# Token-routing index construction spread over Vector, GpSimd and Scalar engines, with a two-plane payload matmul, split index semaphores and extra PE warm-up matmuls

A Trainium2 kernel in raw Bass, reviewed for correctness before it was run.

## The reference

~~~python
import numpy as np
import jax
import jax.numpy as jnp
def _softmax(x, axis=-1):
    return jax.nn.softmax(x, axis=axis)
def _gelu(x):
    return jax.nn.gelu(x, approximate=True)
def _silu(x):
    return jax.nn.silu(x)
def _sigmoid(x):
    return jax.nn.sigmoid(x)
def _layernorm(x, axis=-1, eps=1e-05):
    m = jnp.mean(x, axis=axis, keepdims=True)
    v = jnp.var(x, axis=axis, keepdims=True)
    return (x - m) / jnp.sqrt(v + eps)
def _scatter_add(tgt, idx, src, axis=0):
    return tgt.at[idx].add(src)
def _segment_sum(src, seg, n):
    return jax.ops.segment_sum(src, seg, n)
kernel_name = 'mk_adaln_d1_jaxref_r8_98c7db'
def setup_inputs(seed: int=0):
    np.random.seed(seed)
    _w = jnp.asarray
    def _L0_attn_setup():
        import jax, jax.numpy as jnp
        import numpy as np
        DIM = 128
        HEADS = 16
        HEAD_DIM = DIM // HEADS
        COLLAPSE_THRESHOLD = 0.27
        SHARPNESS = 15.0
        LN_EPS = 1e-05
        NORM_EPS = 1e-12
        def _layernorm(x, gamma, beta):
            mu = jnp.mean(x, axis=-1, keepdims=True)
            var = jnp.mean(jnp.square(x - mu), axis=-1, keepdims=True)
            return (x - mu) * jax.lax.rsqrt(var + LN_EPS) * gamma + beta
        def _l2_normalize(x):
            n = jnp.sqrt(jnp.sum(jnp.square(x), axis=-1, keepdims=True))
            return x / jnp.maximum(n, NORM_EPS)
        key = jax.random.key(seed)
        ks = jax.random.split(key, 9)
        B, T = (2, 256)
        s = 1.0 / np.sqrt(DIM)
        sh = 1.0 / np.sqrt(HEAD_DIM)
        return {'x': jax.random.normal(ks[0], (B, T, DIM), dtype=jnp.float32), 'w_q': jax.random.normal(ks[1], (DIM, DIM), dtype=jnp.float32) * s, 'w_k': jax.random.normal(ks[2], (DIM, DIM), dtype=jnp.float32) * s, 'w_v': jax.random.normal(ks[3], (DIM, DIM), dtype=jnp.float32) * s, 'g_q': jax.random.normal(ks[4], (HEAD_DIM,), dtype=jnp.float32) * sh, 'g_k': jax.random.normal(ks[5], (HEAD_DIM,), dtype=jnp.float32) * sh, 'w_o': jax.random.normal(ks[6], (DIM, DIM), dtype=jnp.float32) * s, 'b_o': jnp.zeros((DIM,), dtype=jnp.float32), 'gamma': jnp.ones((DIM,), dtype=jnp.float32), 'beta': jnp.zeros((DIM,), dtype=jnp.float32)}
    _L0_attn_in = _L0_attn_setup()
    def _L0_ffn_setup():
        import jax, jax.numpy as jnp
        import numpy as np
        D, F, E, K = (128, 344, 8, 2)
        key = jax.random.key(seed)
        k0, k1, k2, k3, k4 = jax.random.split(key, 5)
        s = 0.02
        x = jax.random.normal(k0, (2, 64, D), jnp.float32)
        Ws = jax.random.normal(k1, (D, E), jnp.float32) * s
        bs = jnp.zeros((E,), jnp.float32)
        Wg = jax.random.normal(k2, (E, D, F), jnp.float32) * s
        Wu = jax.random.normal(k3, (E, D, F), jnp.float32) * s
        Wd = jax.random.normal(k4, (E, F, D), jnp.float32) * s
        return {'x': x, 'Ws': Ws, 'bs': bs, 'Wg': Wg, 'Wu': Wu, 'Wd': Wd}
    _L0_ffn_in = _L0_ffn_setup()
    _L0_c = _w((lambda *s: np.random.randn(*s).astype(np.float32) * 0.05)(4, 128))
    _L0_wmod = _w((lambda *s: np.random.randn(*s).astype(np.float32) * 0.05)(128, 6 * 128) * 128 ** (-0.5))
    _d = {'L0_attn_x': _L0_attn_in['x'], 'L0_attn_w_q': _L0_attn_in['w_q'], 'L0_attn_w_k': _L0_attn_in['w_k'], 'L0_attn_w_v': _L0_attn_in['w_v'], 'L0_attn_g_q': _L0_attn_in['g_q'], 'L0_attn_g_k': _L0_attn_in['g_k'], 'L0_attn_w_o': _L0_attn_in['w_o'], 'L0_attn_b_o': _L0_attn_in['b_o'], 'L0_attn_gamma': _L0_attn_in['gamma'], 'L0_attn_beta': _L0_attn_in['beta'], 'L0_ffn_Ws': _L0_ffn_in['Ws'], 'L0_ffn_bs': _L0_ffn_in['bs'], 'L0_ffn_Wg': _L0_ffn_in['Wg'], 'L0_ffn_Wu': _L0_ffn_in['Wu'], 'L0_ffn_Wd': _L0_ffn_in['Wd'], 'L0_c': _L0_c, 'L0_wmod': _L0_wmod}
    _x0 = _d['L0_attn_x']
    _d['L0_attn_x'] = jax.random.normal(jax.random.fold_in(jax.random.key(seed), 1), (4, 512, 128), dtype=_x0.dtype)
    del _x0
    return _d
def reference(L0_attn_x, L0_attn_w_q, L0_attn_w_k, L0_attn_w_v, L0_attn_g_q, L0_attn_g_k, L0_attn_w_o, L0_attn_b_o, L0_attn_gamma, L0_attn_beta, L0_ffn_Ws, L0_ffn_bs, L0_ffn_Wg, L0_ffn_Wu, L0_ffn_Wd, L0_c, L0_wmod):
    def _L0_attn_ref(x, w_q, w_k, w_v, g_q, g_k, w_o, b_o, gamma, beta):
        import jax, jax.numpy as jnp
        import numpy as np
        DIM = 128
        HEADS = 16
        HEAD_DIM = DIM // HEADS
        COLLAPSE_THRESHOLD = 0.27
        SHARPNESS = 15.0
        LN_EPS = 1e-05
        NORM_EPS = 1e-12
        def _layernorm(x, gamma, beta):
            mu = jnp.mean(x, axis=-1, keepdims=True)
            var = jnp.mean(jnp.square(x - mu), axis=-1, keepdims=True)
            return (x - mu) * jax.lax.rsqrt(var + LN_EPS) * gamma + beta
        def _l2_normalize(x):
            n = jnp.sqrt(jnp.sum(jnp.square(x), axis=-1, keepdims=True))
            return x / jnp.maximum(n, NORM_EPS)
        B, T, D = x.shape
        x_norm = _layernorm(x, gamma, beta)
        q = (x_norm @ w_q).reshape(B, T, HEADS, HEAD_DIM).transpose(0, 2, 1, 3)
        k = (x_norm @ w_k).reshape(B, T, HEADS, HEAD_DIM).transpose(0, 2, 1, 3)
        v = (x @ w_v).reshape(B, T, HEADS, HEAD_DIM).transpose(0, 2, 1, 3)
        q = _l2_normalize(q)
        k = _l2_normalize(k)
        align = jnp.einsum('bhqd,bhkd->bhqk', q, k)
        resonance = 0.5 + 0.5 * jnp.tanh((align - COLLAPSE_THRESHOLD) * SHARPNESS)
        gate_q = 0.25 + 0.75 * jax.nn.sigmoid(jnp.einsum('bhtd,d->bht', q, g_q))
        gate_k = 0.25 + 0.75 * jax.nn.sigmoid(jnp.einsum('bhtd,d->bht', k, g_k))
        modulation = resonance * gate_q[..., :, None] * gate_k[..., None, :]
        fused = jnp.einsum('bhqk,bhkd->bhqd', modulation, v)
        fused = fused.transpose(0, 2, 1, 3).reshape(B, T, HEADS * HEAD_DIM)
        return fused @ w_o + b_o
    def _L0_ffn_ref(x, Ws, bs, Wg, Wu, Wd):
        import jax, jax.numpy as jnp
        import numpy as np
        D, F, E, K = (128, 344, 8, 2)
        b, n, d = x.shape
        xt = x.reshape(-1, d)
        logits = xt @ Ws + bs
        topk_w, topk_idx = jax.lax.top_k(logits, K)
        topk_w = jax.nn.softmax(topk_w, axis=-1)
        combine = jnp.sum(jax.nn.one_hot(topk_idx, E, dtype=xt.dtype) * topk_w[..., None], axis=1)
        g = jnp.einsum('td,edf->tef', xt, Wg)
        u = jnp.einsum('td,edf->tef', xt, Wu)
        h = jax.nn.silu(g) * u
        y = jnp.einsum('tef,efd->ted', h, Wd)
        out = jnp.einsum('ted,te->td', y, combine)
        return out.reshape(b, n, d)
    x = L0_attn_x
    mod = (_silu(L0_c) @ L0_wmod).reshape(L0_c.shape[0], 6, 1, -1)
    sa, ca, ga, sb, cb, gb = (mod[:, 0], mod[:, 1], mod[:, 2], mod[:, 3], mod[:, 4], mod[:, 5])
    ga = (2 * (ga >= 0) - 1) * jnp.maximum(jnp.abs(ga), 0.25)
    gb = (2 * (gb >= 0) - 1) * jnp.maximum(jnp.abs(gb), 0.25)
    h = _layernorm(x, axis=-1) * (1 + ca) + sa
    x = x + ga * _L0_attn_ref(h, L0_attn_w_q, L0_attn_w_k, L0_attn_w_v, L0_attn_g_q, L0_attn_g_k, L0_attn_w_o, L0_attn_b_o, L0_attn_gamma, L0_attn_beta)
    h = _layernorm(x, axis=-1) * (1 + cb) + sb
    x = x + gb * _L0_ffn_ref(h, L0_ffn_Ws, L0_ffn_bs, L0_ffn_Wg, L0_ffn_Wu, L0_ffn_Wd)
    return x
_drawn_inputs = setup_inputs
def setup_inputs(seed=0):
    import zlib
    import numpy as np
    out = dict(_drawn_inputs(seed))
    spreads = {'L0_attn_b_o': (0.0, 0.587),
     'L0_attn_gamma': (1.0, 0.2),
     'L0_attn_beta': (0.0, 0.1),
     'L0_ffn_bs': (0.0, 0.8)}
    factors = {'L0_ffn_Ws': 8.0, 'L0_ffn_Wg': 8.0, 'L0_ffn_Wu': 8.0, 'L0_ffn_Wd': 8.0}
    for name, (base, spread) in spreads.items():
        noise = np.random.default_rng([zlib.crc32(name.encode()), seed]).standard_normal(out[name].shape)
        drawn = base * np.exp(spread * noise) if base else spread * noise
        out[name] = jnp.asarray(drawn.astype(out[name].dtype))
    for name, factor in factors.items():
        out[name] = (out[name] * factor).astype(out[name].dtype)
    return out
~~~

## The kernel before

This version passed the check below.

Parts that the change does not touch are left out, as marked.

~~~python
from contextlib import ExitStack
import concourse.bass as bass
from concourse import mybir
ALU = mybir.AluOpType
ACT = mybir.ActivationFunctionType
AX_X = mybir.AxisListType.X
F32 = mybir.dt.float32
F32R = mybir.dt.float32r
I32 = mybir.dt.int32
U32 = mybir.dt.uint32
BF16 = mybir.dt.bfloat16
P = 128
HEADS = 16
QUADS = 4
LANES = 4
THRESHOLD = 0.27
SHARPNESS = 15.0
LN_EPS = 1e-5
NORM_EPS = 1e-12
RSQRT_MAGIC = 0x5F3759DF
def adaln_block(nc, x, w_q, w_k, w_v, g_q, g_k, w_o, b_o, gamma, beta, Ws, bs, Wg, Wu, Wd, c, wmod, out):
    B, T, D = x.shape
    HD = D // HEADS
    TT = T // P
    E, _, F = Wg.shape
    FC = -(-F // P)
    FLAST = F - (FC - 1) * P
    NT = B * TT
    TOP = 2
    NK = TOP * NT
    SLOTS = NK + E - 1
    GRING = 7
    AHEAD = GRING - 1
    STEPS = QUADS * TT
    POST_STEPS = (6, 8)
    GATE_STEP, TURN_STEP, OPERAND_STEPS = 8, 9, (12, 13, 14, 15)
    HEAT_FIRST = 20
    HEAT_STEPS = (0, 5, 6, 7, 8, 9, 10, 11, 12, 13, 14, 15)
    FIRST_STEPS = (1, 4, 5)
    MODS_FIRST = 4
    NG = 2 * HEADS
    PROJ = 3 * D + NG
    assert D == P and HD == 8 and T == TT * P and LANES * QUADS == HEADS and TT == 4
    ctx = ExitStack()
    with ctx:
        def sb(name, shape, dt=F32):
            return ctx.enter_context(nc.sbuf_tensor(name, shape, dt))
        def sem(name):
            return ctx.enter_context(nc.semaphore(name))
        tanh = sb("tanh", [P, 4, 2, T])
# ... lines 51 to 86 left out
        h2T = sb("h2T", [P, TT, D])
        lg = sb("lg", [P, NT, E])
        h2rows = nc.dram_tensor("h2rows", (NT * P, D), F32, kind="Internal").ap()
        yrows = nc.dram_tensor("yrows", ((NK + SLOTS) * P, D), F32, kind="Internal").ap()
# ... lines 91 to 110 left out
        QA = sb("QA", [P, QUADS, TT * P], F32R)
        KA = sb("KA", [P, QUADS, TT * P], F32R)
        GQT = sb("GQT", [P, TT * P])
        Cs = sb("Cs", [P, 1])
        fT = sb("fT", [P, TT * P])
        xb = sb("xb", [P, TT, D])
        st2 = sb("st2", [P, TT, 6])
        mv2 = sb("mv2", [P, TT, 2])
        ve2 = sb("ve2", [P, TT])
        rstd2 = sb("rstd2", [P, TT])
        h2 = sb("h2", [P, TT, D])
        tri = sb("tri", [P, P], BF16)
        onesq = sb("onesq", [P, P], BF16)
        iotap = sb("iotap", [P, P], BF16)
        iotas = sb("iotas", [P, SLOTS])
        part1 = sb("part1", [P, 1])
        knum = sb("knum", [P, 2, NK])
        spare = sb("spare", [P, SLOTS])
        top = sb("top", [P, NT, 8])
        topi = sb("topi", [P, NT, 8], U32)
        topf = sb("topf", [P, NT, 8])
        dl = sb("dl", [P, NT])
        th = sb("th", [P, NT])
        w12 = sb("w12", [P, TOP, NT])
        oh = sb("oh", [P, TOP, NT, E])
        pick = sb("pick", [P, NT, E], BF16)
        before = sb("before", [P, NT + 1, E], BF16)
        tot = sb("tot", [P, 4, E])
        toti = sb("toti", [P, E], I32)
        tend = sb("tend", [P, E])
        tbase = sb("tbase", [P, E])
        slot3 = sb("slot3", [P, NT, E])
        slotm = sb("slotm", [P, TOP, NT, E])
        slot = sb("slot", [P, NK])
        sloti = sb("sloti", [P, 3, NK], I32)
        slotf = sb("slotf", [P, 2, NK])
        lo1h = gvz[:].rearrange("p t i j e -> p (t i j e)").bitcast(BF16)[:, 0:NK * P].rearrange(
            "p (n q) -> p n q", q=P)
        hi1h = room[:].rearrange("p a q -> p (a q)").bitcast(BF16)[:, 0:NK * 3 * SLOTS].rearrange(
            "p (n a j) -> p n a j", n=NK, a=3)
        eotc = sb("eotc", [P, SLOTS, E])
        eotf = sb("eotf", [P, SLOTS])
        eot = sb("eot", [P, SLOTS], I32)
        inv = sb("inv", [P, 4, SLOTS])
        gidx = sb("gidx", [P, SLOTS], I32)
        sidx = sb("sidx", [P, SLOTS], I32)
        xg = sb("xg", [P, GRING, D])
        yv = sb("yv", [P, GRING, D])
        turned_hi = QA[:, 0:3].rearrange("p a (k q) -> p a k q", k=FC + 1)
        turned_lo = KA[:, 0:3].rearrange("p a (k q) -> p a k q", k=FC + 1)
        y12 = (room[:].rearrange("p a (t d) -> p (a t) d", d=D),
               gvz[:].rearrange("p t i j e -> p (t i j e)").rearrange("p (n d) -> p n d", d=D))
        S = ctx.enter_context(nc.psum_tensor("S", [P, 2, 2, 512], F32))
        AV = ctx.enter_context(nc.psum_tensor("AV", [P, 512], F32))
        R = ctx.enter_context(nc.psum_tensor("R", [P, 3, 512], F32))
        s_c, s_wm, s_wqkv, s_small, s_bo = sem("s_c"), sem("s_wm"), sem("s_wqkv"), sem("s_small"), sem("s_bo")
# ... lines 167 to 201 left out
        ring_free_act = sem("ring_free_act")
        scores_ready = sem("scores_ready")
        tanh_ready = sem("tanh_ready")
        av_done = sem("av_done")
        fused_ready = sem("fused_ready")
        xb_ready = sem("xb_ready")
        var2_ready = sem("var2_ready")
        rstd2_ready = sem("rstd2_ready")
        h2_ready = sem("h2_ready")
        h2_stored = sem("h2_stored")
        route_in = sem("route_in")
        rank_ready = sem("rank_ready")
        onehot_ready = sem("onehot_ready")
        inv_ready = sem("inv_ready")
        idx_ready = sem("idx_ready")
        gathered = [sem(f"gathered{i}") for i in range(GRING)]
        scattered = [sem(f"scattered{i}") for i in range(GRING)]
        turn_done = sem("turn_done")
        turned_hi_ready = sem("turned_hi_ready")
        turned_lo_ready = sem("turned_lo_ready")
        y_loaded = [sem(f"y_loaded{b}") for b in range(B)]
        y1_ready = sem("y1_ready")
        mix_ready = sem("mix_ready")
        split_ready = sem("split_ready")
        wsplit = sem("wsplit")
        wlo = sem("wlo")
# ... lines 228 to 237 left out
        TURNS = range(-3, SLOTS)
        def turn_parts(m):
            return 0 if m >= 0 else FC, FC + 1 if m + 3 < SLOTS else FC
        def turn_bank(m):
            k0, k1 = turn_parts(m)
            return (AV[:], R[:, 2])[m % 2][:, k0 * P:k1 * P].rearrange("p (k q) -> p k q", q=P)
        assert F <= FC * P and (FC + 1) * P == 512
        xs = x.rearrange("b (p t) d -> p b t d", t=TT)
        outs = out.rearrange("b (p t) d -> p b t d", t=TT)
        NW = 2 * E
        block = ctx.enter_context(nc.Block())
        USE = {}
# ... lines 250 to 255 left out
        def freed(*key):
            mine = by_scalar(key)
            count = sum(1 for k in order[:USE[key] + 1] if by_scalar(k) == mine)
            return (ring_free_act if mine else ring_free), count
        def operand_uses(b, i):
            use("q", b, i)
# ... lines 262 to 303 left out
        def _(sp):
# ... lines 305 to 318 left out
            for n in range(3 * E):
                if n >= 2:
                    sp.wait_ge(wlo, n - 1)
                if n < NW:
                    W = Wg if n < E else Wu
                    sp.dma_start(wraw[:, n % 2, 0:F], W[n % E]).then_inc(s_raw[n % 2], 16)
                else:
                    e = n - NW
                    sp.dma_start(wraw[:, n % 2, 0:(FC - 1) * D],
                                 Wd[e, 0:(FC - 1) * P].rearrange("(k p) d -> p k d", p=P)).then_inc(s_raw[n % 2], 16)
                    sp.dma_start(wraw[0:FLAST, n % 2, (FC - 1) * D:FC * D],
                                 Wd[e, (FC - 1) * P:F]).then_inc(s_raw[n % 2], 16)
            yr_v = yrows[0:NK * P].rearrange("(k b t p) d -> b k p t d", k=TOP, b=B, t=TT)
            for i in range(GRING):
                sp.wait_ge(scattered[i], 16 * len(range(i, SLOTS, GRING)))
            for b in range(B):
                for k in range(TOP):
                    sp.dma_start(y12[k][:, TT * b:TT * (b + 1)], yr_v[b, k]).then_inc(y_loaded[b], 16)
            for b in (0, 1, 2, 3):
# ... lines 338 to 341 left out
        def _(pool):
            g = nc.gpsimd
            chain = [0]
            def link(ins):
                chain[0] += 1
                ins.then_inc(pool_chain, 1)
                pool.wait_ge(pool_chain, chain[0])
            link(g.memset(ident[:], 0.0))
            g.affine_select(out=ident[:], in_=ident[:], compare_op=ALU.not_equal, fill=1.0, base=0,
                            pattern=[[-1, P]], channel_multiplier=1).then_inc(ident_ready, 1)
            g.memset(mhalf[:], -0.5)
            g.memset(warm[:], 1.0).then_inc(warm_ready, 1)
            g.memset(gvz[:], 0.0)
            g.memset(wraw[:], 0.0)
            g.memset(tanh_bias[:], -THRESHOLD * SHARPNESS)
            g.memset(ones[:], 1.0)
            g.memset(onesq[:], 1.0)
            g.memset(before[:, 0], 0.0)
            link(g.memset(tri[:], 1.0))
            g.affine_select(out=tri[:], in_=tri[:], compare_op=ALU.is_gt, fill=0.0, base=0,
                            pattern=[[1, P]], channel_multiplier=-1)
            g.iota(iotap[:], [[1, P]], base=0, channel_multiplier=0, allow_small_or_imprecise_dtypes=True)
            g.iota(iotas[:], [[1, SLOTS]], base=0, channel_multiplier=0, allow_small_or_imprecise_dtypes=True)
            g.iota(part1[:], [[0, 1]], base=1, channel_multiplier=1, allow_small_or_imprecise_dtypes=True)
            g.iota(spare[:], [[P, SLOTS]], base=NK * P + 1, channel_multiplier=1,
                   allow_small_or_imprecise_dtypes=True)
            g.iota(knum[:, 0], [[0, TOP], [1, NT]], base=0, channel_multiplier=0,
                   allow_small_or_imprecise_dtypes=True)
            g.iota(knum[:, 1], [[NT, TOP], [0, NT]], base=0, channel_multiplier=0,
                   allow_small_or_imprecise_dtypes=True)
            g.iota(iota8[:], [[1, E]], base=0, channel_multiplier=0,
                   allow_small_or_imprecise_dtypes=True).then_inc(consts_ready, 1)
            pool.wait_ge(s_wqkv, 48)
            g.tensor_copy(wvp.rearrange("p (j i d) -> p i j d", j=LANES, i=QUADS),
                          wv[:].rearrange("p (i j d) -> p i j d", i=QUADS, j=LANES)).then_inc(wvp_ready, 1)
            def power(dst, src, ready, n):
                pool.wait_ge(ready, n)
                return g.tensor_tensor(dst, src, mhalf[:], ALU.pow)
            def weights(n):
                pool.wait_ge(wsplit, n + 1)
                if n < NW:
                    hi, lo = ((wgh, wgl), (wuh, wul))[n // E]
                    e = n % E
                    g.tensor_tensor(lo[:, e], wraw[:, n % 2, 0:F], hi[:, e].bitcast(F32),
                                    ALU.subtract).then_inc(wlo, 1)
                else:
                    e = n - NW
                    g.tensor_tensor(wd[:, e, :, 1], wraw[:, n % 2].rearrange("p (k d) -> p k d", d=D),
                                    wd[:, e, :, 0].bitcast(F32), ALU.subtract).then_inc(wlo, 1)
            def norm(b, which):
                power(rstd[:], ve[:], var_ready, 2 * b + which + 1).then_inc(rstd_ready, 1)
            def squares(b, half):
                t0, t1 = half * TT // 2, (half + 1) * TT // 2
                pool.wait_ge(*freed("qkv", b, t1 - 1))
                if b >= 1:
                    pool.wait_ge(rn_ready, b)
                g.tensor_tensor(sq[:, t0:t1], proj[:, t0:t1, 0:2 * D], proj[:, t0:t1, 0:2 * D],
                                ALU.mult).then_inc(sq_ready, 1)
            def unit_qk(b):
                pool.wait_ge(rn_ready, b + 1)
                q = proj[:, :, 0:2 * D].rearrange("p t (g d) -> p t g d", d=HD)
                g.tensor_tensor(q, q, yr[:].rearrange("p (t g) -> p t g", t=TT).unsqueeze(3).to_broadcast(
                    [P, TT, NG, HD]), ALU.mult).then_inc(qn_ready, 1)
            def gated(b):
                pool.wait_ge(gate_ready, b + 1)
                if b >= 1:
                    pool.wait_ge(ring_full, USE[("csum", b - 1)] + 1)
                    pool.wait_ge(gvz_ready, QUADS * b)
                for tt in range(TT):
                    gk = gate[:, tt, HEADS:NG].rearrange("p (i j) -> p j i", j=LANES)
                    last = g.tensor_tensor(gv[:, tt].rearrange("p (j i d) -> p j i d", j=LANES, d=HD),
                                           proj[:, tt, 2 * D + NG:PROJ].rearrange(
                                               "p (j i d) -> p j i d", j=LANES, d=HD),
                                           gk.unsqueeze(3).to_broadcast([P, LANES, QUADS, HD]), ALU.mult)
                last.then_inc(gv_ready, 1)
                for tt in range(TT):
# ... lines 418 to 421 left out
            def residual(b):
                if b >= 1:
                    pool.wait_ge(var2_ready, b)
                g.tensor_tensor(xb[:], xin[:, b], gab[:, b].unsqueeze(1).to_broadcast([P, TT, D]),
                                ALU.add).then_inc(xb_ready, 1)
            def store_h2(b):
                pool.wait_ge(h2_ready, b + 1)
                pool.dma_start(h2rows[TT * P * b:TT * P * (b + 1)].rearrange("(t p) d -> p t d", p=P),
                               h2[:]).then_inc(h2_stored, 16)
# ... lines 431 to 437 left out
            for b in range(B):
# ... lines 439 to 460 left out
                weights(n + 3)
                if b == 0:
                    pool.wait_ge(mod_ready, 2)
                    pool.wait_ge(s_bo, 16)
                    g.tensor_tensor(gab[:], mod[:, :, 2], bo[:].unsqueeze(1).to_broadcast([P, B, D]),
                                    ALU.mult).then_inc(gab_ready, 1)
                    pool.wait_ge(gab_ready, 1)
                weights(n + 4)
                weights(n + 5)
            residual(B - 1)
            norm2(B - 1)
            store_h2(B - 1)
            pool.wait_ge(h2_stored, 16 * B)
            pool.wait_ge(idx_ready, 2)
            def gather(j):
                if j >= GRING:
                    pool.wait_ge(turn_done, j - GRING + 1)
                pool.indirect_dma_start(xg[:, j % GRING], None, h2rows,
                                        bass.IndirectOffsetOnAxis(ap=gidx[:, j:j + 1], axis=0)
                                        ).then_inc(gathered[j % GRING], 16)
            for j in range(AHEAD):
                gather(j)
            for j in range(SLOTS):
                if j + AHEAD < SLOTS:
                    gather(j + AHEAD)
                pool.wait_ge(y_ready, j + 1)
                pool.indirect_dma_start(yrows, bass.IndirectOffsetOnAxis(ap=sidx[:, j:j + 1], axis=0),
                                        yv[:, j % GRING], None).then_inc(scattered[j % GRING], 16)
            for b in (1, 3):
                pool.wait_ge(y2_ready, b + 1)
                y = y12[0][:, TT * b:TT * (b + 1)]
                g.tensor_tensor(y, y, mod[:, b, 5].unsqueeze(1).to_broadcast([P, TT, D]), ALU.mult
                                ).then_inc(yg_ready, 1)
                if b == 1:
                    pool.wait_ge(yg_ready, 1)
                    g.tensor_tensor(x1[:, b], y, x1[:, b], ALU.add).then_inc(yo_ready[b], 1)
        @block.scalar
        def _(act):
            a = nc.scalar
            with nc.allow_non_contiguous_dma(reason="small transposed and column loads"):
                act.dma_start(cT[:], c.rearrange("b d -> d b")).then_inc(s_c, 16)
                act.dma_start(gam[:], gamma.rearrange("(d a) -> d a", a=1)).then_inc(s_small, 16)
                act.dma_start(bet[:], beta.rearrange("(d a) -> d a", a=1)).then_inc(s_small, 16)
            act.dma_start(gqk[:, 0], g_q.partition_broadcast(P)).then_inc(s_small, 16)
            act.dma_start(gqk[:, 1], g_k.partition_broadcast(P)).then_inc(s_small, 16)
            act.dma_start(ws[:], Ws).then_inc(s_small, 16)
            act.dma_start(bsb[:], bs.partition_broadcast(P)).then_inc(s_small, 16)
            act.wait_ge(warm_ready, 1)
            a.activation(gt[:, 0, 0:1], warm[:, 0:1], ACT.Silu)
            act.wait_ge(s_c, 16)
            a.activation(siluc[:], cT[:], ACT.Silu).then_inc(silu_c_ready, 1)
            def gates(b):
                act.wait_ge(dots_ready, b + 1)
                if b >= 1:
                    act.wait_ge(gate_ready, b)
                a.activation(gt[:], dots[:], ACT.Tanh, scale=0.5).then_inc(gt_ready, 1)
            def full(*key):
                act.wait_ge(ring_full, USE[key] + 1)
                return R[:, USE[key] % 3]
            def turned_qk(b):
                for a, name in enumerate(("qT", "kT")):
                    r = full(name, b)
                    if b >= 1:
                        act.wait_ge(ring_full, USE[("k", b - 1, QUADS - 1)] + 1)
                    if b == 0:
                        act.wait_ge(spread_ready, 1)
                    a_hi = qkT_hi[:, a]
                    nc.scalar.activation(a_hi, r[:], ACT.Copy).then_inc(hi_ready, 1)
            def operand(b, i):
                r = full("q", b, i)
                if b >= 1:
                    act.wait_ge(scores_ready, 2 * (STEPS * (b - 1) + TT * (i + 1)))
                a.activation(QA[:, i], r[:], ACT.Copy).then_inc(ring_free_act, 1)
            for b in range(B):
                for half in range(2):
                    if (b, half) != (0, 0):
                        r = full("mod", b, half)
                        for n in range(3):
                            last = a.activation(mod[:, b, 3 * half + n], r[:, n * D:(n + 1) * D], ACT.Copy,
                                                bias=1.0 if n == 1 else 0.0)
                        last.then_inc(ring_free_act, 1)
            for tt in range(TT):
                if tt == 0:
                    act.wait_ge(wgate_ready, 1)
                r = full("qkv", 0, tt)
                a.activation(sq[:, tt], r[:, 0:2 * D], ACT.Square).then_inc(sq_ready, 1)
                a.activation(proj[:, tt], r[:, 0:PROJ], ACT.Copy).then_inc(ring_free_act, 1)
            gates(0)
            turned_qk(0)
            operand(0, 0)
            act.wait_ge(consts_ready, 1)
            for b in range(B):
                more = b + 1 < B
                for s in range(STEPS):
                    for pr in range(2):
                        n = 2 * (STEPS * b + s) + pr
                        act.wait_ge(scores_ready, n + 1)
                        if n >= 4:
                            act.wait_ge(av_done, (n - 4) // 2 + 1)
                        a.activation(tanh[:, n % 4], S[:, pr], ACT.Tanh, bias=tanh_bias[:, 0:1],
                                     scale=SHARPNESS).then_inc(tanh_ready, 1)
                    if b == 0 and s in FIRST_STEPS:
                        operand(0, 1 + FIRST_STEPS.index(s))
                    if s == GATE_STEP and more:
                        gates(b + 1)
                    if s == TURN_STEP and more:
                        turned_qk(b + 1)
                    if s in OPERAND_STEPS and more:
                        operand(b + 1, OPERAND_STEPS.index(s))
            act.wait_ge(dl_ready, 1)
            a.activation(th[:], dl[:], ACT.Tanh, scale=0.5).then_inc(th_ready, 1)
            def turn_hi(m):
                k0, k1 = turn_parts(m)
                act.wait_ge(turn_done, m + 4)
                a.activation(turned_hi[:, m % 3, k0:k1], turn_bank(m), ACT.Copy).then_inc(turned_hi_ready, 1)
            turn_hi(-3)
            turn_hi(-2)
            for j in range(SLOTS + 1):
                if j < SLOTS:
                    act.wait_ge(gu_ready, j + 1)
                    if j >= 2:
                        act.wait_ge(hid_ready, j - 1)
                    a.activation(sg[:, j % 2], S[:, j % 2, 0, 0:F], ACT.Silu).then_inc(silu_ready, 1)
                turn_hi(j - 1)
            for b in range(B):
                act.wait_ge(y_loaded[b], 16 * TOP)
                for tt in range(TT):
                    n = TT * b + tt
                    last = a.activation(y12[0][:, n], y12[0][:, n], ACT.Copy, scale=w12[:, 0, n:n + 1])
                last.then_inc(y1_ready, 1)
        @block.vector
        def _(dve):
# ... lines 593 to 603 left out
            link(v.tensor_reduce(head32[:], ident[:].rearrange("p (i r) -> p r i", i=QUADS), AX_X, ALU.add))
            h4 = head32[:].rearrange("p (j d) -> p j d", d=HD).unsqueeze(2).to_broadcast([P, LANES, 2, HD])
            for k in range(2):
                v.tensor_copy(spread_f[:, k].rearrange("p (j u w d) -> p j u w d", j=LANES, u=2, w=2)[:, :, k], h4)
# ... lines 608 to 611 left out
            dve.wait_ge(silu_c_ready, 1)
            v.tensor_copy(silub, siluc[:].unsqueeze(2).to_broadcast([P, B, P])).then_inc(silu_b_ready, 1)
            dve.wait_ge(s_wqkv, 48)
            dve.wait_ge(s_small, 96)
# ... lines 616 to 620 left out
            def mod_first():
                r = full("mod", 0, 0)
                v.tensor_copy(mod[:, 0, 0], r[:, 0:D])
                v.tensor_copy(mod[:, 0, 2], r[:, 2 * D:3 * D])
                v.tensor_scalar(mod[:, 0, 1], r[:, D:2 * D], 1.0, None, ALU.add).then_inc(ring_free, 1)
                dve.wait_ge(ring_free, 1)
            def mod_gates(half):
# ... lines 628 to 635 left out
            def stats(src, st, mv, ve, var_sem):
# ... lines 637 to 641 left out
                link(last)
                v.tensor_scalar(ve[:], mv[:, :, 1], LN_EPS, None, ALU.add).then_inc(var_sem, 1)
            def normalize(dst, src, mv, rstd, ready, n):
                dve.wait_ge(ready, n)
# ... lines 646 to 738 left out
            def fuse(b):
# ... lines 740 to 742 left out
                dve.wait_ge(*freed("csum", b))
                v.scalar_tensor_tensor(fT[:], AV[:], Cs[:, 0:1], GQT[:], ALU.add, ALU.mult).then_inc(fused_ready, 1)
            def post_x1(b):
                r = full("wo", b)
                dve.wait_ge(xb_ready, b + 1)
                v.tensor_tensor(x1[:, b], r[:].rearrange("p (t d) -> p t d", t=TT),
                                mod[:, b, 2].unsqueeze(1).to_broadcast([P, TT, D]), ALU.mult).then_inc(ring_free, 1)
                dve.wait_ge(*freed("wo", b))
                link(v.tensor_tensor(x1[:, b], x1[:, b], xb[:], ALU.add))
# ... lines 752 to 771 left out
            def post_logit(b):
                r = full("logit", b)
                v.tensor_tensor(lg[:, TT * b:TT * (b + 1)], r[:, 0:TT * E].rearrange("p (t e) -> p t e", e=E),
                                bsb[:].unsqueeze(1).to_broadcast([P, TT, E]), ALU.add).then_inc(ring_free, 1)
                dve.wait_ge(*freed("logit", b))
            def choose(b):
# ... lines 778 to 894 left out
            link(v.memset(hid[:, :, F:FC * P], 0.0))
            v.tensor_tensor(dl[:], top[:, :, 0], top[:, :, 1], ALU.subtract).then_inc(dl_ready, 1)
            dve.wait_ge(rank_ready, 1)
            rank, total = R[:, 0, 0:NT * E], R[:, 0, NT * E:NT * E + E]
            link(v.tensor_scalar(toti[:], total, float(P - 1), None, ALU.add))
            link(v.tensor_scalar(toti[:], toti[:], 7, None, ALU.arith_shift_right))
            link(v.tensor_copy(tot[:, 0], toti[:]))
            cur = 0
            for step in (1, 2, 4):
                v.tensor_copy(tot[:, cur + 1, 0:step], tot[:, cur, 0:step])
                link(v.tensor_tensor(tot[:, cur + 1, step:E], tot[:, cur, step:E], tot[:, cur, 0:E - step], ALU.add))
                cur += 1
            link(v.tensor_tensor(tbase[:], tot[:, 3], tot[:, 0], ALU.subtract))
            link(v.tensor_scalar(tbase[:], tbase[:], float(P), None, ALU.mult))
            link(v.tensor_tensor(slot3[:], rank.rearrange("p (n e) -> p n e", e=E),
                                 tbase[:].unsqueeze(1).to_broadcast([P, NT, E]), ALU.add))
            for k in range(TOP):
                last = v.tensor_tensor(slotm[:, k], oh[:, k], slot3[:], ALU.mult)
            link(last)
            link(v.tensor_reduce(slot[:], slotm[:].rearrange("p k n e -> p (k n) e"), AX_X, ALU.add))
            link(v.tensor_copy(sloti[:, 0], slot[:]))
            v.tensor_scalar(sloti[:, 1], sloti[:, 0], P - 1, None, ALU.bitwise_and)
            link(v.tensor_scalar(sloti[:, 2], sloti[:, 0], 7, None, ALU.arith_shift_right))
            link(v.tensor_copy(slotf[:], sloti[:, 1:3]))
            link(v.tensor_tensor(hi1h[:, :, 2], iotas[:].unsqueeze(1).to_broadcast([P, NK, SLOTS]),
                                 slotf[:, 1].unsqueeze(2).to_broadcast([P, NK, SLOTS]), ALU.is_equal))
            v.tensor_scalar(hi1h[:, :, 0], hi1h[:, :, 2], part1[:, 0:1], None, ALU.mult)
            v.tensor_tensor(hi1h[:, :, 1], hi1h[:, :, 2], knum[:, 0].unsqueeze(2).to_broadcast([P, NK, SLOTS]),
                            ALU.mult)
            v.tensor_tensor(hi1h[:, :, 2], hi1h[:, :, 2], knum[:, 1].unsqueeze(2).to_broadcast([P, NK, SLOTS]),
                            ALU.mult)
            for n in range(NK):
                v.tensor_scalar(lo1h[:, n], iotap[:], slotf[:, 0, n:n + 1], None,
                                ALU.is_equal).then_inc(onehot_ready, 1)
            link(v.tensor_tensor(eotc[:], iotas[:].unsqueeze(2).to_broadcast([P, SLOTS, E]),
                                 tot[:, 3].unsqueeze(1).to_broadcast([P, SLOTS, E]), ALU.is_ge))
            link(v.tensor_reduce(eotf[:], eotc[:], AX_X, ALU.add))
            v.tensor_scalar(eot[:], eotf[:], float(E - 1), None, ALU.min).then_inc(idx_ready, 1)
            dve.wait_ge(inv_ready, 1)
            got = R[:, 1, 0:3 * SLOTS].rearrange("p (a j) -> p a j", a=3)
            link(v.tensor_copy(inv[:, 0:3], got))
            link(v.tensor_scalar(inv[:, 3], inv[:, 1], float(P), -1.0, ALU.mult, ALU.add))
            link(v.tensor_tensor(inv[:, 1], inv[:, 3], inv[:, 0], ALU.add))
            v.tensor_scalar(gidx[:], inv[:, 1], 0.0, None, ALU.max)
            link(v.scalar_tensor_tensor(inv[:, 2], inv[:, 2], float(P), inv[:, 1], ALU.mult, ALU.add))
            link(v.tensor_scalar(inv[:, 0], inv[:, 0], 0.0, None, ALU.is_equal))
            link(v.tensor_tensor(inv[:, 0], inv[:, 0], spare[:], ALU.mult))
            v.tensor_tensor(sidx[:], inv[:, 0], inv[:, 2], ALU.add).then_inc(idx_ready, 1)
            dve.wait_ge(th_ready, 1)
            v.tensor_scalar(w12[:, 0], th[:], 0.5, 0.5, ALU.mult, ALU.add)
            link(v.tensor_scalar(w12[:, 1], th[:], -0.5, 0.5, ALU.mult, ALU.add))
            def turn_lo(m):
                k0, k1 = turn_parts(m)
                dve.wait_ge(turned_hi_ready, m + 4)
                v.tensor_tensor(turned_lo[:, m % 3, k0:k1], turn_bank(m),
                                turned_hi[:, m % 3, k0:k1].bitcast(F32), ALU.subtract).then_inc(turned_lo_ready, 1)
            turn_lo(-3)
            turn_lo(-2)
            for j in range(SLOTS + 2):
                if j < SLOTS:
# ... lines 955 to 976 left out
            def finish(b):
                y = y12[0][:, TT * b:TT * (b + 1)]
                link(v.tensor_tensor(y, y, mod[:, b, 5].unsqueeze(1).to_broadcast([P, TT, D]), ALU.mult))
                v.tensor_tensor(x1[:, b], y, x1[:, b], ALU.add).then_inc(yo_ready[b], 1)
            add_second(0)
# ... lines 982 to 990 left out
        def _(pe):
# ... lines 992 to 1008 left out
            def prep_qkv(b, tt):
                r = claim("qkv", b, tt)
                pe.wait_ge(*freed("hn", b))
                mm(r[:, 0:2 * D + NG], xnT[:, tt], wproj[:, 0:2 * D + NG], start=True, stop=True)
                mm(r[:, 2 * D + NG:PROJ], hT[:, tt], wvp, start=True, stop=True).then_inc(ring_full, 1)
            def prep_gate(b):
                pe.wait_ge(gqe_ready, b + 1)
# ... lines 1016 to 1048 left out
            def values(b, s):
# ... lines 1050 to 1059 left out
                last.then_inc(av_done, 1)
            def post(b, part):
                if part == 0:
                    pe.wait_ge(fused_ready, b + 1)
# ... lines 1064 to 1070 left out
                else:
# ... lines 1072 to 1075 left out
                    last.then_inc(ring_full, 1)
            def heat(to, count):
                for _ in range(count):
                    mm(to, warm[:, 0:P], warm[:], start=True, stop=True)
            for n in range(2 * B):
                b, half = n // 2, n % 2
                r = claim("mod", b, half)
                mm(r[:, 0:3 * D], silub[:, b], wm[:, 3 * half * D:3 * (half + 1) * D], start=True,
                   stop=True).then_inc(ring_full, 1)
                if n == MODS_FIRST - 1:
                    pe.wait_ge(ident_ready, 1)
# ... lines 1087 to 1091 left out
            pe.wait_ge(consts_ready, 1)
            heat(AV[:], HEAT_FIRST)
            turn_qk(0)
            heat(AV[:], 6)
            prep_operand(0, 0)
            for b in range(B):
# ... lines 1098 to 1114 left out
                        prep_gate(b)
                    if b == 0 and s == FIRST_STEPS[2]:
                        prep_operand(0, 3)
                    if s in POST_STEPS and b >= 1:
                        post(b - 1, 1 + POST_STEPS.index(s))
                    if more and s == TURN_STEP:
                        turn_qk(b + 1)
                    if more and s in OPERAND_STEPS:
                        prep_operand(b + 1, OPERAND_STEPS.index(s))
            values(B - 1, STEPS - 1)
            for part in range(3):
                post(B - 1, part)
            pe.wait_ge(dl_ready, 1)
            rank = R[:, 0, 0:NT * E]
            mm(rank, onesq[:], before[:, 0:NT].rearrange("p n e -> p (n e)"), start=True, stop=False)
            mm(rank, tri[:], pick[:].rearrange("p n e -> p (n e)"), start=False, stop=True)
            mm(R[:, 0, NT * E:NT * E + E], onesq[:], before[:, NT], start=True, stop=True).then_inc(rank_ready, 1)
            for n in range(NK):
                pe.wait_ge(onehot_ready, n + 1)
                last = mm(R[:, 1, 0:3 * SLOTS], lo1h[:, n], hi1h[:, n].rearrange("p a j -> p (a j)"),
                          start=n == 0, stop=n == NK - 1)
            last.then_inc(inv_ready, 1)
            pe.wait_ge(wlo, 3 * E)
            pe.wait_ge(idx_ready, 2)
            def expert(j):
                return nc.tensor.value_load(eot[0:1, j:j + 1], min_val=0, max_val=E - 1)
            def up(j, e):
                pe.wait_ge(turned_lo_ready, j + 1)
                if j >= 2:
                    pe.wait_ge(hid_ready, j - 1)
                G, U = S[:, j % 2, 0, 0:F], S[:, j % 2, 1, 0:F]
                hi, lo = turned_hi[:, j % 3, FC], turned_lo[:, j % 3, FC]
                def w(t):
                    return t[:, bass.ds(e, 1)].rearrange("p a f -> p (a f)")
                mm(G, hi, w(wgh), start=True, stop=False)
                mm(G, hi, w(wgl), start=False, stop=False)
                mm(U, hi, w(wuh), start=True, stop=False)
                mm(U, hi, w(wul), start=False, stop=False)
                mm(G, lo, w(wgh), start=False, stop=True)
                mm(U, lo, w(wuh), start=False, stop=True).then_inc(gu_ready, 1)
            def turn(m):
                if m >= -1:
# ... lines 1157 to 1162 left out
                for k in range(k0, k1):
                    src = hid[:, m % 2, k * P:(k + 1) * P] if k < FC else xg[:, (m + 3) % GRING]
                    last = nc.tensor.transpose(turn_bank(m)[:, k - k0], src, ident[:])
                last.then_inc(turn_done, 1)
            def down(j, e):
# ... lines 1168 to 1171 left out
                for k in range(FC):
                    rows = P if k < FC - 1 else FLAST
                    hi, lo = turned_hi[0:rows, j % 3, k], turned_lo[0:rows, j % 3, k]
                    w = wd[0:rows, bass.ds(e, 1), k].rearrange("p a u d -> p a (u d)")
                    both = (y, hi, w.rearrange("p a d -> p (a d)"))
                    one = (y[:, 0:D], lo, w[:, :, 0:D].rearrange("p a d -> p (a d)"))
                    if k < FC - 1:
                        mm(*both, start=k == 0, stop=False)
                        mm(*one, start=False, stop=False)
                    else:
                        mm(*one, start=False, stop=False)
                        mm(*both, start=False, stop=True).then_inc(down_done, 1)
            es = {}
            turn(-3)
# ... lines 1186 to 1194 left out
_INS = ["x", "w_q", "w_k", "w_v", "g_q", "g_k", "w_o", "b_o", "gamma", "beta"]
_FFN = ["Ws", "bs", "Wg", "Wu", "Wd"]
def kernel(**inputs):
# ... lines 1198 to 1203 left out
    for name in names:
        a = np.ascontiguousarray(inputs[name])
        arrays[f"in_{name}"] = a
        args.append(nc.dram_tensor(f"in_{name}", a.shape, mybir.dt.from_np(a.dtype), kind="ExternalInput").ap())
    out = nc.dram_tensor("out_x", arrays["in_L0_attn_x"].shape, F32, kind="ExternalOutput").ap()
# ... lines 1209 to 1212 left out
~~~

## The change

The change shortens the serial stretch between the routing ranks and the first expert gather. GpSimd builds 14 of the 32 row one-hots, ScalarE forms the partition payload, and the two pick planes `knum` become one plane `picks`, so the inverting matmul carries 78 columns instead of 117. The gather index is recovered by masking with `NT * P - 1` and is released before the scatter index. Dummy matmuls into `AV` keep the PE clock up through the waits.

~~~diff
--- before.py
+++ after.py
@@ -34,8 +34,10 @@
     STEPS = QUADS * TT
     POST_STEPS = (6, 8)
     GATE_STEP, TURN_STEP, OPERAND_STEPS = 8, 9, (12, 13, 14, 15)
     HEAT_FIRST = 20
+    HEAT_COUNTS = (20, 4, 10, 24, 10)
+    ROWS_POOL = 14
     HEAT_STEPS = (0, 5, 6, 7, 8, 9, 10, 11, 12, 13, 14, 15)
     FIRST_STEPS = (1, 4, 5)
     MODS_FIRST = 4
     NG = 2 * HEADS
@@ -123,9 +125,9 @@
         onesq = sb("onesq", [P, P], BF16)
         iotap = sb("iotap", [P, P], BF16)
         iotas = sb("iotas", [P, SLOTS])
         part1 = sb("part1", [P, 1])
-        knum = sb("knum", [P, 2, NK])
+        picks = sb("picks", [P, NK])
         spare = sb("spare", [P, SLOTS])
         top = sb("top", [P, NT, 8])
         topi = sb("topi", [P, NT, 8], U32)
         topf = sb("topf", [P, NT, 8])
@@ -150,9 +152,10 @@
             "p (n a j) -> p n a j", n=NK, a=3)
         eotc = sb("eotc", [P, SLOTS, E])
         eotf = sb("eotf", [P, SLOTS])
         eot = sb("eot", [P, SLOTS], I32)
-        inv = sb("inv", [P, 4, SLOTS])
+        inv = sb("inv", [P, 3, SLOTS])
+        gnum = sb("gnum", [P, SLOTS], I32)
         gidx = sb("gidx", [P, SLOTS], I32)
         sidx = sb("sidx", [P, SLOTS], I32)
         xg = sb("xg", [P, GRING, D])
         yv = sb("yv", [P, GRING, D])
@@ -210,9 +213,13 @@
         h2_ready = sem("h2_ready")
         h2_stored = sem("h2_stored")
         route_in = sem("route_in")
         rank_ready = sem("rank_ready")
+        slot_ready = sem("slot_ready")
         onehot_ready = sem("onehot_ready")
+        onehot_pool_ready = sem("onehot_pool_ready")
+        tile_onehot_ready = sem("tile_onehot_ready")
+        row_payload_ready = sem("row_payload_ready")
         inv_ready = sem("inv_ready")
         idx_ready = sem("idx_ready")
         gathered = [sem(f"gathered{i}") for i in range(GRING)]
         scattered = [sem(f"scattered{i}") for i in range(GRING)]
@@ -364,12 +371,9 @@
             g.iota(iotas[:], [[1, SLOTS]], base=0, channel_multiplier=0, allow_small_or_imprecise_dtypes=True)
             g.iota(part1[:], [[0, 1]], base=1, channel_multiplier=1, allow_small_or_imprecise_dtypes=True)
             g.iota(spare[:], [[P, SLOTS]], base=NK * P + 1, channel_multiplier=1,
                    allow_small_or_imprecise_dtypes=True)
-            g.iota(knum[:, 0], [[0, TOP], [1, NT]], base=0, channel_multiplier=0,
-                   allow_small_or_imprecise_dtypes=True)
-            g.iota(knum[:, 1], [[NT, TOP], [0, NT]], base=0, channel_multiplier=0,
-                   allow_small_or_imprecise_dtypes=True)
+            g.iota(picks[:], [[1, NK]], base=0, channel_multiplier=0, allow_small_or_imprecise_dtypes=True)
             g.iota(iota8[:], [[1, E]], base=0, channel_multiplier=0,
                    allow_small_or_imprecise_dtypes=True).then_inc(consts_ready, 1)
             pool.wait_ge(s_wqkv, 48)
             g.tensor_copy(wvp.rearrange("p (j i d) -> p i j d", j=LANES, i=QUADS),
@@ -469,8 +473,12 @@
                 weights(n + 5)
             residual(B - 1)
             norm2(B - 1)
             store_h2(B - 1)
+            pool.wait_ge(slot_ready, 1)
+            for n in range(ROWS_POOL):
+                g.tensor_scalar(lo1h[:, n], iotap[:], slotf[:, 0, n:n + 1], None,
+                                ALU.is_equal).then_inc(onehot_pool_ready, 1)
             pool.wait_ge(h2_stored, 16 * B)
             pool.wait_ge(idx_ready, 2)
             def gather(j):
                 if j >= GRING:
@@ -482,8 +490,10 @@
                 gather(j)
             for j in range(SLOTS):
                 if j + AHEAD < SLOTS:
                     gather(j + AHEAD)
+                if j == 0:
+                    pool.wait_ge(idx_ready, 3)
                 pool.wait_ge(y_ready, j + 1)
                 pool.indirect_dma_start(yrows, bass.IndirectOffsetOnAxis(ap=sidx[:, j:j + 1], axis=0),
                                         yv[:, j % GRING], None).then_inc(scattered[j % GRING], 16)
             for b in (1, 3):
@@ -568,8 +578,10 @@
                     if s in OPERAND_STEPS and more:
                         operand(b + 1, OPERAND_STEPS.index(s))
             act.wait_ge(dl_ready, 1)
             a.activation(th[:], dl[:], ACT.Tanh, scale=0.5).then_inc(th_ready, 1)
+            act.wait_ge(tile_onehot_ready, 1)
+            a.activation(hi1h[:, :, 0], hi1h[:, :, 2], ACT.Copy, scale=part1[:, 0:1]).then_inc(row_payload_ready, 1)
             def turn_hi(m):
                 k0, k1 = turn_parts(m)
                 act.wait_ge(turn_done, m + 4)
                 a.activation(turned_hi[:, m % 3, k0:k1], turn_bank(m), ACT.Copy).then_inc(turned_hi_ready, 1)
@@ -914,33 +926,31 @@
             link(v.tensor_reduce(slot[:], slotm[:].rearrange("p k n e -> p (k n) e"), AX_X, ALU.add))
             link(v.tensor_copy(sloti[:, 0], slot[:]))
             v.tensor_scalar(sloti[:, 1], sloti[:, 0], P - 1, None, ALU.bitwise_and)
             link(v.tensor_scalar(sloti[:, 2], sloti[:, 0], 7, None, ALU.arith_shift_right))
-            link(v.tensor_copy(slotf[:], sloti[:, 1:3]))
-            link(v.tensor_tensor(hi1h[:, :, 2], iotas[:].unsqueeze(1).to_broadcast([P, NK, SLOTS]),
-                                 slotf[:, 1].unsqueeze(2).to_broadcast([P, NK, SLOTS]), ALU.is_equal))
-            v.tensor_scalar(hi1h[:, :, 0], hi1h[:, :, 2], part1[:, 0:1], None, ALU.mult)
-            v.tensor_tensor(hi1h[:, :, 1], hi1h[:, :, 2], knum[:, 0].unsqueeze(2).to_broadcast([P, NK, SLOTS]),
+            v.tensor_copy(slotf[:], sloti[:, 1:3]).then_inc(slot_ready, 1)
+            dve.wait_ge(slot_ready, 1)
+            v.tensor_tensor(hi1h[:, :, 2], iotas[:].unsqueeze(1).to_broadcast([P, NK, SLOTS]),
+                            slotf[:, 1].unsqueeze(2).to_broadcast([P, NK, SLOTS]), ALU.is_equal
+                            ).then_inc(tile_onehot_ready, 1)
+            dve.wait_ge(tile_onehot_ready, 1)
+            v.tensor_tensor(hi1h[:, :, 1], hi1h[:, :, 2], picks[:].unsqueeze(2).to_broadcast([P, NK, SLOTS]),
                             ALU.mult)
-            v.tensor_tensor(hi1h[:, :, 2], hi1h[:, :, 2], knum[:, 1].unsqueeze(2).to_broadcast([P, NK, SLOTS]),
-                            ALU.mult)
-            for n in range(NK):
+            for n in range(ROWS_POOL, NK):
                 v.tensor_scalar(lo1h[:, n], iotap[:], slotf[:, 0, n:n + 1], None,
                                 ALU.is_equal).then_inc(onehot_ready, 1)
             link(v.tensor_tensor(eotc[:], iotas[:].unsqueeze(2).to_broadcast([P, SLOTS, E]),
                                  tot[:, 3].unsqueeze(1).to_broadcast([P, SLOTS, E]), ALU.is_ge))
             link(v.tensor_reduce(eotf[:], eotc[:], AX_X, ALU.add))
             v.tensor_scalar(eot[:], eotf[:], float(E - 1), None, ALU.min).then_inc(idx_ready, 1)
             dve.wait_ge(inv_ready, 1)
-            got = R[:, 1, 0:3 * SLOTS].rearrange("p (a j) -> p a j", a=3)
-            link(v.tensor_copy(inv[:, 0:3], got))
-            link(v.tensor_scalar(inv[:, 3], inv[:, 1], float(P), -1.0, ALU.mult, ALU.add))
-            link(v.tensor_tensor(inv[:, 1], inv[:, 3], inv[:, 0], ALU.add))
-            v.tensor_scalar(gidx[:], inv[:, 1], 0.0, None, ALU.max)
-            link(v.scalar_tensor_tensor(inv[:, 2], inv[:, 2], float(P), inv[:, 1], ALU.mult, ALU.add))
-            link(v.tensor_scalar(inv[:, 0], inv[:, 0], 0.0, None, ALU.is_equal))
-            link(v.tensor_tensor(inv[:, 0], inv[:, 0], spare[:], ALU.mult))
-            v.tensor_tensor(sidx[:], inv[:, 0], inv[:, 2], ALU.add).then_inc(idx_ready, 1)
+            got = R[:, 1, 0:2 * SLOTS].rearrange("p (a j) -> p a j", a=2)
+            link(v.tensor_copy(inv[:, 0], got[:, 0]))
+            link(v.scalar_tensor_tensor(inv[:, 1], got[:, 1], float(P), inv[:, 0], ALU.mult, ALU.add))
+            link(v.tensor_scalar(gnum[:], inv[:, 1], 1.0, 0.0, ALU.subtract, ALU.max))
+            v.tensor_scalar(gidx[:], gnum[:], NT * P - 1, None, ALU.bitwise_and).then_inc(idx_ready, 1)
+            link(v.scalar_tensor_tensor(inv[:, 2], inv[:, 1], 0.0, spare[:], ALU.is_equal, ALU.mult))
+            v.scalar_tensor_tensor(sidx[:], inv[:, 1], -1.0, inv[:, 2], ALU.add, ALU.add).then_inc(idx_ready, 1)
             dve.wait_ge(th_ready, 1)
             v.tensor_scalar(w12[:, 0], th[:], 0.5, 0.5, ALU.mult, ALU.add)
             link(v.tensor_scalar(w12[:, 1], th[:], -0.5, 0.5, ALU.mult, ALU.add))
             def turn_lo(m):
@@ -1123,18 +1133,25 @@
                         prep_operand(b + 1, OPERAND_STEPS.index(s))
             values(B - 1, STEPS - 1)
             for part in range(3):
                 post(B - 1, part)
+                heat(AV[:], HEAT_COUNTS[part])
             pe.wait_ge(dl_ready, 1)
             rank = R[:, 0, 0:NT * E]
             mm(rank, onesq[:], before[:, 0:NT].rearrange("p n e -> p (n e)"), start=True, stop=False)
             mm(rank, tri[:], pick[:].rearrange("p n e -> p (n e)"), start=False, stop=True)
             mm(R[:, 0, NT * E:NT * E + E], onesq[:], before[:, NT], start=True, stop=True).then_inc(rank_ready, 1)
+            heat(AV[:], HEAT_COUNTS[3])
+            pe.wait_ge(row_payload_ready, 1)
             for n in range(NK):
-                pe.wait_ge(onehot_ready, n + 1)
-                last = mm(R[:, 1, 0:3 * SLOTS], lo1h[:, n], hi1h[:, n].rearrange("p a j -> p (a j)"),
+                if n < ROWS_POOL:
+                    pe.wait_ge(onehot_pool_ready, n + 1)
+                else:
+                    pe.wait_ge(onehot_ready, n - ROWS_POOL + 1)
+                last = mm(R[:, 1, 0:2 * SLOTS], lo1h[:, n], hi1h[:, n, 0:2].rearrange("p a j -> p (a j)"),
                           start=n == 0, stop=n == NK - 1)
             last.then_inc(inv_ready, 1)
+            heat(AV[:], HEAT_COUNTS[4])
             pe.wait_ge(wlo, 3 * E)
             pe.wait_ge(idx_ready, 2)
             def expert(j):
                 return nc.tensor.value_load(eot[0:1, j:j + 1], min_val=0, max_val=E - 1)
~~~

## The check

The check is the build for the chip, then a run in the instruction-level simulator with its race detector on. The run must end, and the outputs must be finite and agree with the reference within bounds. The ways it can end:

A. it passes
B. a data race: two accesses to the same memory (SBUF, PSUM or DRAM) that nothing orders, a PSUM bank conflict among them
C. a semaphore race: a wait that different increments can meet, or an increment or clear that is not ordered with a wait and can change what the wait sees
D. deadlock or hang: instructions wait on each other for ever, whether the build finds the cycle, the simulator stops, or the run times out
E. NaN or inf turns up in an output or on the way
F. wrong values: finite, but they differ from the reference by more than the check allows
G. a read of memory that was never written or still holds another tile's data, or an access out of bounds
H. the build refuses the kernel: no space, an operand or instruction that the hardware rules do not allow, or a check of the builder such as low-precision accumulation
I. the chip stops the program with an error

## The review, before the run

Constants: NT = 16, NK = 32, SLOTS = 39, E = 8, P = 128, ROWS_POOL = 14.

**1. `hi1h` (alias of `room`), the place deserving least trust.** Previously DVE wrote all three planes, then the 32 `lo1h` one-hots. PE waited `onehot_ready >= n + 1` before every matmul, so the first DVE one-hot also proved that the earlier plane writes were done. The new matmul n reads `hi1h[:, n, 0:2]`, whose planes have two writers.
- Plane 0 comes from ScalarE: `a.activation(hi1h[:, :, 0], ...).then_inc(row_payload_ready, 1)`. PE waits for that, so plane 0 is ordered.
- Plane 1 comes from DVE: `v.tensor_tensor(hi1h[:, :, 1], hi1h[:, :, 2], picks[:]..., ALU.mult)`. It carries no increment. The next DVE increments that follow it are those of `onehot_ready`, from the n = 14 one-hot on.

For n = 0..13 PE waits only on `row_payload_ready` and `onehot_pool_ready`. ScalarE starts from `tile_onehot_ready`, which DVE raises before the plane 1 write. GpSimd starts from `slot_ready`, earlier still. Neither path contains the plane 1 write. The first DVE increment after that write which PE observes is `pe.wait_ge(onehot_ready, n - ROWS_POOL + 1)` at n = 14. Fourteen matmuls therefore read `hi1h[:, 0:14, 1]` with nothing ordering them after its writer.

Timing does not order it, and the two whole passes take similar times. Both passes cover 32 × 39 = 1248 elements and start from the same semaphore.
- The Trainium skill's ScalarE page (Activation LUTs) gives 186 ns plus 93 ns for the pointer scale plus 0.833 ns per element, about 1.32 µs.
- The skill's VectorE page (DVE Perf Modes) gives (N + 151)/0.96 for an fp32 `tensor_tensor`, about 1.46 µs. The fp32 `picks` operand rules out the 16-bit mode.

GpSimd has been building one-hots since before the tile one-hot. With no edge, PE could read plane 1 while it still holds old `room` bytes, which would corrupt `gidx` and `sidx`.

**2. `lo1h` (alias of `gvz`).** GpSimd writes n < 14 and DVE writes n >= 14, so they are disjoint. PE's earlier reads of `gvz` precede `rank_ready`, which precedes `slot_ready`. `slotf` is covered by `slot_ready`. `iotap` is covered through `consts_ready`, PE, `rank_ready` and DVE. Safe.

**3. Counts.** `onehot_pool_ready` reaches 14 and the waits ask 1..14. `onehot_ready` reaches 18 and the waits ask 1..18. `idx_ready` goes eot 1, gidx 2, sidx 3. Gathers wait for 2 and the first scatter waits for 3. PE's wait for 2 covers `eot` and also the last DVE read of `R[:, 1]`, which is linked before `gidx`. Safe.

**4. Deadlock.** `rank_ready` → DVE `slot_ready` and `tile_onehot_ready` → ScalarE and GpSimd → PE → `inv_ready` → DVE. No cycle.

**5. PSUM.** `heat(AV[:], ...)` follows `post(B - 1, 0)`, which waits `fused_ready`, so DVE has finished with AV. The heats between the rank and inversion matmuls use a different bank from R. `turn(-2)` reuses AV later, in PE order. `R[:, 1]` is written only after `row_payload_ready`, which follows DVE's earlier ring reads. Safe.

**6. Arithmetic.** Filled slot: inv1 = 128·pick + p + 1. `gnum` = 128·pick + p, and masking with 2047 gives 128·(pick mod 16) + p. `sidx` = 128·pick + p. Empty slot: `gidx` = 0 and `sidx` = -1 + NK·P + 1 + p + 128j. These equal the old results. Payloads up to 128 are exact in bf16.

**7. Operand rules.** Only one PSUM input is used per DVE instruction. The pointer scale on an ACT Copy already appears in the kernel. GpSimd touches SBUF only. `tensor_scalar` with `is_equal` on GpSimd is new here, a small build risk. `inv`, `gnum` and `picks` together take less space than before.

Chances: A 5%, B 87%, C 1%, D 1%, E 1%, F 2%, G 1%, H 2%, I 0%.

Forecast: B.

## The result

The version failed with a data race.

~~~text
RaceCondition: Single-core race (core 0)
READ(room) without proper synchronization with prior op WRITE(room) which is DVE instruction #477, but this READ is only synchronized with DVE instructions through #476.
Prior Instruction I-2284 : DVE TensorTensor wait:S[tile_onehot_ready]>=1 out=[dt.bfloat16@room_set+39:[[4096, 128], [117, 32], [1, 39]]] in=[dt.bfloat16@room_set+78:[[4096, 128], [117, 32], [1, 39]], dt.float32@picks_set:[[32, 128], [1, 32], [0, 39]]] op=AluOpType.mult 
Current Instruction I-4155 :  PE Matmult wait:S[onehot_pool_ready]>=1 out=[dt.float32@R_set+512:[[1536, 128], [1, 78]]] in=[dt.bfloat16@room_set:[[4096, 128], [1, 78]], dt.bfloat16@gvz_set:[[4096, 128], [1, 128]]] start_tensor_calc=True stop_tensor_calc=False tile_size=(128, 128) tile_position=(0, 0) 
Prior Instruction Traceback:
  File
~~~

## The repair

A later version passed the same check. Against the failing version:

~~~diff
--- before.py
+++ after.py
@@ -212,19 +212,19 @@
         rstd2_ready = sem("rstd2_ready")
         h2_ready = sem("h2_ready")
         h2_stored = sem("h2_stored")
         route_in = sem("route_in")
         rank_ready = sem("rank_ready")
         slot_ready = sem("slot_ready")
         onehot_ready = sem("onehot_ready")
         onehot_pool_ready = sem("onehot_pool_ready")
         tile_onehot_ready = sem("tile_onehot_ready")
-        row_payload_ready = sem("row_payload_ready")
+        payload_ready = sem("payload_ready")
         inv_ready = sem("inv_ready")
         idx_ready = sem("idx_ready")
         gathered = [sem(f"gathered{i}") for i in range(GRING)]
         scattered = [sem(f"scattered{i}") for i in range(GRING)]
         turn_done = sem("turn_done")
         turned_hi_ready = sem("turned_hi_ready")
         turned_lo_ready = sem("turned_lo_ready")
         y_loaded = [sem(f"y_loaded{b}") for b in range(B)]
         y1_ready = sem("y1_ready")
@@ -574,19 +574,19 @@
                     if s == GATE_STEP and more:
                         gates(b + 1)
                     if s == TURN_STEP and more:
                         turned_qk(b + 1)
                     if s in OPERAND_STEPS and more:
                         operand(b + 1, OPERAND_STEPS.index(s))
             act.wait_ge(dl_ready, 1)
             a.activation(th[:], dl[:], ACT.Tanh, scale=0.5).then_inc(th_ready, 1)
             act.wait_ge(tile_onehot_ready, 1)
-            a.activation(hi1h[:, :, 0], hi1h[:, :, 2], ACT.Copy, scale=part1[:, 0:1]).then_inc(row_payload_ready, 1)
+            a.activation(hi1h[:, :, 0], hi1h[:, :, 2], ACT.Copy, scale=part1[:, 0:1]).then_inc(payload_ready, 1)
             def turn_hi(m):
                 k0, k1 = turn_parts(m)
                 act.wait_ge(turn_done, m + 4)
                 a.activation(turned_hi[:, m % 3, k0:k1], turn_bank(m), ACT.Copy).then_inc(turned_hi_ready, 1)
             turn_hi(-3)
             turn_hi(-2)
             for j in range(SLOTS + 1):
                 if j < SLOTS:
                     act.wait_ge(gu_ready, j + 1)
@@ -928,19 +928,19 @@
             v.tensor_scalar(sloti[:, 1], sloti[:, 0], P - 1, None, ALU.bitwise_and)
             link(v.tensor_scalar(sloti[:, 2], sloti[:, 0], 7, None, ALU.arith_shift_right))
             v.tensor_copy(slotf[:], sloti[:, 1:3]).then_inc(slot_ready, 1)
             dve.wait_ge(slot_ready, 1)
             v.tensor_tensor(hi1h[:, :, 2], iotas[:].unsqueeze(1).to_broadcast([P, NK, SLOTS]),
                             slotf[:, 1].unsqueeze(2).to_broadcast([P, NK, SLOTS]), ALU.is_equal
                             ).then_inc(tile_onehot_ready, 1)
             dve.wait_ge(tile_onehot_ready, 1)
             v.tensor_tensor(hi1h[:, :, 1], hi1h[:, :, 2], picks[:].unsqueeze(2).to_broadcast([P, NK, SLOTS]),
-                            ALU.mult)
+                            ALU.mult).then_inc(payload_ready, 1)
             for n in range(ROWS_POOL, NK):
                 v.tensor_scalar(lo1h[:, n], iotap[:], slotf[:, 0, n:n + 1], None,
                                 ALU.is_equal).then_inc(onehot_ready, 1)
             link(v.tensor_tensor(eotc[:], iotas[:].unsqueeze(2).to_broadcast([P, SLOTS, E]),
                                  tot[:, 3].unsqueeze(1).to_broadcast([P, SLOTS, E]), ALU.is_ge))
             link(v.tensor_reduce(eotf[:], eotc[:], AX_X, ALU.add))
             v.tensor_scalar(eot[:], eotf[:], float(E - 1), None, ALU.min).then_inc(idx_ready, 1)
             dve.wait_ge(inv_ready, 1)
             got = R[:, 1, 0:2 * SLOTS].rearrange("p (a j) -> p a j", a=2)
@@ -1135,19 +1135,19 @@
             for part in range(3):
                 post(B - 1, part)
                 heat(AV[:], HEAT_COUNTS[part])
             pe.wait_ge(dl_ready, 1)
             rank = R[:, 0, 0:NT * E]
             mm(rank, onesq[:], before[:, 0:NT].rearrange("p n e -> p (n e)"), start=True, stop=False)
             mm(rank, tri[:], pick[:].rearrange("p n e -> p (n e)"), start=False, stop=True)
             mm(R[:, 0, NT * E:NT * E + E], onesq[:], before[:, NT], start=True, stop=True).then_inc(rank_ready, 1)
             heat(AV[:], HEAT_COUNTS[3])
-            pe.wait_ge(row_payload_ready, 1)
+            pe.wait_ge(payload_ready, 2)
             for n in range(NK):
                 if n < ROWS_POOL:
                     pe.wait_ge(onehot_pool_ready, n + 1)
                 else:
                     pe.wait_ge(onehot_ready, n - ROWS_POOL + 1)
                 last = mm(R[:, 1, 0:2 * SLOTS], lo1h[:, n], hi1h[:, n, 0:2].rearrange("p a j -> p (a j)"),
                           start=n == 0, stop=n == NK - 1)
             last.then_inc(inv_ready, 1)
             heat(AV[:], HEAT_COUNTS[4])
~~~

## Which parts matter

Each of these was run through the same check:

- the repair without its part at lines 937 to 937 (from `ALU.mult)`) of the failing version: deadlocked ("DeadlockException: Deadlock detected! / simulate(): machine quiescent with 19 timeline(s) still parked — deadlock: /   core 0 I-1187: parked on SemWait { wait: SyncWait { sync_type: semaphore, id: 177, ant_name: Some("turn_done"), wait_mode: sem_ge_imm, wait_value: Some(1), wait_reg: None }, receive_overhead_ns: 8 }")

## Why

**The fault.** After the change, the planes that PE reads from `hi1h` have two writers, and before its first 14 inverting matmuls PE waits for only one of them.

- ScalarE writes plane 0 and signals it: `a.activation(hi1h[:, :, 0], ...).then_inc(row_payload_ready, 1)`.
- DVE writes plane 1 with `v.tensor_tensor(hi1h[:, :, 1], hi1h[:, :, 2], picks[:]..., ALU.mult)`, which carries no increment.

PE then does `pe.wait_ge(row_payload_ready, 1)`, and for `n < ROWS_POOL` also `pe.wait_ge(onehot_pool_ready, n + 1)`. Matmul n reads `hi1h[:, n, 0:2]`, which is both planes.

**Why neither wait covers plane 1.** DVE raises `tile_onehot_ready` on the instruction just before the plane 1 multiply, and that is what ScalarE waits for. DVE raises `slot_ready` one instruction earlier still, and that is what GpSimd waits for. Both chains leave DVE before the plane 1 write.

The first increment after that write which PE waits for is the first `onehot_ready`. PE asks for it at n = 14.

In the earlier version every inverting matmul waited on `onehot_ready`, raised by DVE after all the plane writes. Moving the first 14 row one-hots to GpSimd removed that implied order.

**The message.** The write is to `room_set+39` with steps `[117, 32], [1, 39]`. That is plane 1 of all 32 picks, with `picks_set` as the second input. The read starts at `room_set` and spans 78 columns, planes 0 and 1 of pick 0.

The wait `onehot_pool_ready>=1` and `start_tensor_calc=True` both give n = 0. "Only synchronized with DVE instructions through #476" fits the chain through `tile_onehot_ready`: #476 is the instruction before #477, and in code order that is the `is_equal` which raises that semaphore.

**What the repair does.** Two lines matter.

- `ALU.mult).then_inc(payload_ready, 1)` makes the plane 1 write signal its completion.
- `pe.wait_ge(payload_ready, 2)` makes PE wait for both writers. The semaphore receives exactly two increments, one from each engine, so 2 cannot be met while either plane is unfinished, whichever lands first.

This is a cure. It adds the missing edge before the first reading matmul. Renaming `row_payload_ready` to `payload_ready` orders nothing.

**The part that was run.** Without the increment on the DVE multiply, `payload_ready` stops at 1 and the run deadlocks. In PE's code, `pe.wait_ge(payload_ready, 2)` comes before `turn(-3)`, which raises `turn_done`. ScalarE has passed its payload write and reached `turn_hi(-3)`, which waits for `turn_done` at m + 4 = 1. The parked wait in the message has that name and value.

GpSimd's `gather(7)` would wait for the same value, but GpSimd comes first to its `idx_ready` wait. That wait needs `inv_ready`, which PE has not raised. So ScalarE, DVE and GpSimd all wait on PE, and PE waits for an increment that no instruction makes.

**What is not settled.** That part shows the increment is needed once the wait asks for 2. Adding the increment but leaving the wait at 1 was not run. By the code either writer could then meet it, so it would not prove plane 1. The tool printed only the first racing read. That matmuls n = 1 to 13 share the fault follows from the waits, not from a message.

## On a chip

Yes, it could do harm: PE could read old `room` bytes in plane 1 and so produce wrong gather and scatter indices. This rests on the code, which has no edge between the two engines, and on the Trainium skill's architecture page, which says engines run independently and unsynchronised access to the same memory is a real hazard. No chip run is shown, so how often the timing would expose it is not known.

## The review in hindsight

The review was right in letter and in place. The deciding step was to ask what each old wait had proved beyond its name: "the first DVE one-hot also proved that the earlier plane writes were done". It then followed both new chains back to the DVE instruction they leave from and found "Neither path contains the plane 1 write". The message names exactly that write, and a PE read whose wait is `onehot_pool_ready>=1`.

Its claim of fourteen affected matmuls follows from the code, though the tool confirms only the first. The timing estimates, about 1.32 µs against 1.46 µs, were not needed for the verdict: the missing edge alone decides it, and no run shown measured those durations.

## What to carry to other kernels

When part of a producer's work moves to another engine, list every write that the old wait covered by program order, not only the one it was named for. For each consumer instruction, name every writer of the bytes it reads, and trace each new wait back to the exact instruction that raises it; a write issued after that instruction is not covered by that wait. When one semaphore collects writers on different engines that nothing else orders, and the reader needs all of them, check that each engine increments it, that no other increment can stand in for a missing one, and that the wait asks for the full sum: a sum that the increments never reach deadlocks, as the run of the part showed.
